# A change to a kernel

A Trainium2 kernel in raw Bass. Each change is traced through the code before it is run; then its result is given, and at the end why.

## The inputs

From the reference program:

~~~python
kernel_name = 'mk_decoder_postln_d1_seqx_r2_2adac8'
~~~

The reference program's inputs, by name, type and shape:

~~~text
x: float32 [16, 224, 512]
ctx_1024: float32 [16, 750, 512]
L0_attn_ln_gamma: float32 [512]
L0_attn_ln_beta: float32 [512]
L0_attn_w_qkv: float32 [512, 3072]
L0_attn_w_out: float32 [1024, 512]
L0_attn_log_temp: float32 [1]
L0_xattn_Wq: float32 [512, 512]
L0_xattn_bq: float32 [512]
L0_xattn_Wk: float32 [512, 512]
L0_xattn_bk: float32 [512]
L0_xattn_Wv: float32 [512, 512]
L0_xattn_bv: float32 [512]
L0_xattn_We: float32 [512, 512]
L0_xattn_be: float32 [512]
L0_ffn_ln1_weight: float32 [512]
L0_ffn_ln1_bias: float32 [512]
L0_ffn_ln2_weight: float32 [512]
L0_ffn_ln2_bias: float32 [512]
L0_ffn_qkv_weight: float32 [768, 512]
L0_ffn_proj_weight: float32 [512, 512]
L0_ffn_router_weight: float32 [512, 8]
L0_ffn_moe_w1: float32 [8, 512, 1024]
L0_ffn_moe_w2: float32 [8, 1024, 512]
~~~

## The kernel

This version passes the check below. Parts that the changes do not touch are left out, as marked.

~~~python
import math
from contextlib import ExitStack, contextmanager
import concourse.bass as bass
from concourse import mybir
F32 = mybir.dt.float32
BF16 = mybir.dt.bfloat16
I32 = mybir.dt.int32
U32 = mybir.dt.uint32
I16 = mybir.dt.int16
I8 = mybir.dt.int8
ALU = mybir.AluOpType
ACT = mybir.ActivationFunctionType
# ... lines 13 to 17 left out
P = 128
NB, NS, D = 16, 224, 512
T = NB * NS
TT = T // P
# ... lines 22 to 30 left out
LG = 4
# ... lines 32 to 35 left out
def phase(nc, prefix, *names):
    with ExitStack() as st:
        sems = [st.enter_context(nc.semaphore(f"{prefix}_{n}")) for n in names]
        yield sems
        with nc.Block(f"{prefix}_clear") as block:
            @block.gpsimd
            def _(pool):
                for s in sems:
                    pool.sem_clear(s)
# ... lines 45 to 59 left out
def decoder_kernel(nc, a, out):
    V, S, G, PE = nc.vector, nc.scalar, nc.gpsimd, nc.tensor
    ctx = ExitStack()
    with ctx:
# ... lines 64 to 103 left out
        E, FF = 8, 1024
# ... lines 105 to 192 left out
        def deviations(act, stat, var_done, std_done):
            act.wait_ge(var_done, 1)
            S.activation(stat[:, :, 1], stat[:, :, 0], ACT.Sqrt, bias=col("eps"), scale=1.0).then_inc(std_done, 1)
# ... lines 196 to 203 left out
        def normalised(prefix, rows, stat, then=None, measured=False):
            per = 1 if then is None else 1 + then.steps
            with phase(nc, prefix, "st", "ch", "var", "std") as (sts, chs, var_done, std_done), nc.Block() as block:
                @block.vector
                def _(dve):
                    if not measured:
                        statistics(dve, rows, stat, sts, chs, var_done, std_done)
                    with dve.Fori(0, TT // LG) as i:
                        ch = Chain(dve, chs, i * per + (0 if measured else 6))
                        tiles = [rows[:, bass.ts(i * LG + q, 1), :].rearrange("p a d -> p (a d)") for q in range(LG)]
# ... lines 214 to 511 left out
        with ExitStack() as st:
# ... lines 513 to 518 left out
            with phase(nc, "dq", "g0", "g1", "us", "mm", "fr", "ch", "lv", "ac", "ex", "rs", "s0", "s1") as (
# ... lines 520 to 535 left out
                def _(dve):
                    dve.sem_inc(bank_free, 2)
                    with dve.Fori(0, NB // 2) as pair:
                        i = pair * 2
                        for u in range(2):
                            dve.wait_ge(stored[u], pair * 16 + 16)
                            for hg in range(NG):
# ... lines 543 to 547 left out
                                raw = group_psum(hg).rearrange("p h (a n) -> p h a n", a=2)
# ... lines 549 to 616 left out
        with ExitStack() as st:
# ... lines 618 to 635 left out
            with phase(nc, "av", "l0", "l1", "sm", "ex", "ab", "tr", "at", "pv", "kp") as (
# ... lines 637 to 652 left out
                def _(act):
# ... lines 654 to 657 left out
                    def body(b, u, first):
# ... lines 659 to 672 left out
                def _(dve):
# ... lines 674 to 678 left out
                    def body(b, u, first):
# ... lines 680 to 699 left out
                def _(pe):
# ... lines 701 to 710 left out
                    def body(b, u, first):
# ... lines 712 to 813 left out
        r2_d = scratch("xattn_rows", (T, D))
# ... lines 815 to 822 left out
        be = sb("bias_e", [HALF, D], F32, L2)
# ... lines 824 to 901 left out
        with phase(nc, "x2", "c", "x", "y0", "y1", "yb", "cmm", "chi", "clo", "qmm", "qmv", "kmm", "kmv", "vmm", "vmv", "rmm", "rfr", "nmx", "tmm", "tmv",
# ... lines 903 to 931 left out
            def _(sp):
# ... lines 933 to 943 left out
                def body(b, before, u, more):
# ... lines 945 to 964 left out
            def _(pool):
                with pool.Fori(0, NB // 2) as pair:
                    for u in range(2):
# ... lines 968 to 970 left out
                        for g in range(NG2):
                            for t in range(TP):
# ... lines 973 to 975 left out
                                G.tensor_tensor(pair2[:, t, :, :], prob[:, t, :, 0:NS], prob[:, t, :, NS:2 * NS], ALU.add).then_inc(paired, 1)
            @block.tensor
            def _(pe):
# ... lines 979 to 984 left out
                def unit(kind, i, at, b, u):
                    if kind == M:
# ... lines 987 to 990 left out
                        last.then_inc(t_mm, 1)
                    elif kind == C:
                        if i == 0:
                            pe.wait_ge(ctx_in, b * 16 + 16)
                        if i == MT:
                            pe.wait_ge(x_in, b * 16 + 16)
# ... lines 997 to 1002 left out
                    elif kind == Q:
                        pe.wait_ge(c_rest, b * NC2 + NC2)
                        cols = slice(i * P, (i + 1) * P)
                        three(psum[:, at, 0:NS], lambda k: Wh["q"][:, k, cols], lambda k: Wl["q"][:, k, cols],
                              lambda k: x1T_h[:, k, :], lambda k: x1T_l[:, k, :]).then_inc(q_mm, 1)
                    elif kind == K:
# ... lines 1009 to 1011 left out
                        three(psum[:, at, 0:HC], lambda k: Wh["k"][:, k, cols], lambda k: Wl["k"][:, k, cols],
                              lambda k: ctxT_h[:, k, keys], lambda k: ctxT_l[:, k, keys]).then_inc(k_mm, 1)
                    elif kind == VV:
                        pe.wait_ge(c_rest, b * NC2 + MT)
                        keys = slice(i * MC, (i + 1) * MC)
                        three(psum[0:MC, at, :], lambda k: ctxT_h[:, k, keys], lambda k: ctxT_l[:, k, keys],
                              lambda k: Wh["v"][:, k, :], lambda k: Wl["v"][:, k, :]).then_inc(v_mm, 1)
# ... lines 1019 to 1023 left out
                def emptied(kind, i, b):
# ... lines 1025 to 1028 left out
                    elif kind == Q:
                        pe.wait_ge(q_moved, b * NG2 + (i + 1))
                    elif kind == K:
                        pe.wait_ge(k_moved, b * (2 * NG2) + (i + 1))
                    elif kind == VV:
                        pe.wait_ge(v_moved, b * MT + (i + 1))
                    else:
                        pe.wait_ge(o_read, b * 2 + (i + 1))
# ... lines 1037 to 1079 left out
                def body(b, u, first, last):
                    b_next, b_before = b + 1, b - 1 if not first else None
                    for g in range(NG2):
                        n = b * NG2 + g
                        more = not (last and g == NG2 - 1)
# ... lines 1085 to 1088 left out
                        def next_max(i):
                            if not more:
                                return
                            if i == 0:
                                pe.wait_ge(q_moved, n + 2)
                                pe.wait_ge(k_moved, n * 2 + 4)
# ... lines 1095 to 1108 left out
                        def next_values(t):
                            if t == 0:
                                pe.wait_ge(attended, n + 1)
                                if g == 0:
                                    pe.wait_ge(v_moved, b * MT + MT)
# ... lines 1114 to 1128 left out
                def first():
                    for i, (kind, j) in enumerate(FIRST):
                        if i >= 2:
                            emptied(*FIRST[i - 2], 0)
                        unit(kind, j, 4 + i % 2, 0, 0)
                    pe.wait_ge(v_moved, MT)
                    pe.wait_ge(q_moved, NG2)
                    pe.wait_ge(k_moved, 2 * NG2)
                    for i in range(4):
                        if i >= 1:
                            pe.wait_ge(r_free, i)
                        row_max(0, 0, 0, i)
                def final():
                    sums(NB * NG2 - 1, NG2 - 1, TP - 1)
                    for i in range(2):
                        if i == 0:
                            pe.wait_ge(o_read, 2 * NB - 2)
# ... lines 1146 to 1149 left out
            def _(act):
                def unit(kind, i, at, b, u):
                    if kind == M:
                        act.wait_ge(t_mm, b * NG2 + (i + 1))
# ... lines 1154 to 1159 left out
                    elif kind == Q:
                        act.wait_ge(q_mm, b * NG2 + (i + 1))
                        S.activation(qT[:, u, i, :], psum[:, at, 0:NS], ACT.Identity, bias=bias[:, 0, i:i + 1], scale=1.0).then_inc(q_moved, 1)
                    elif kind == K:
                        act.wait_ge(k_mm, b * (2 * NG2) + (i + 1))
                        S.activation(k_place(u, i), psum[:, at, 0:HC], ACT.Identity, bias=bias[:, 1, i // 2:i // 2 + 1], scale=1.0).then_inc(k_moved, 1)
                    elif kind == VV:
                        act.wait_ge(v_mm, b * MT + (i + 1))
                        S.copy(vR[:, u, i, :], psum[0:MC, at, :]).then_inc(v_moved, 1)
                def body(b, u, first, last):
# ... lines 1170 to 1184 left out
                def first():
                    for i, (kind, j) in enumerate(FIRST):
                        unit(kind, j, 4 + i % 2, 0, 0)
                loop(act, first, body, lambda: None)
            @block.vector
            def _(dve):
                PER = 4
                def unit(kind, i, at, b, u):
# ... lines 1193 to 1197 left out
                    elif kind == O:
# ... lines 1199 to 1201 left out
                        V.tensor_tensor(y2[:, u, i, :], psum[0:HALF, at, :], y2[:, u, i, :], ALU.add).then_inc(o_read, 1)
# ... lines 1203 to 1214 left out
                def body(b, u, first, last):
                    for g in range(NG2):
                        n = b * NG2 + g
                        more = not (last and g == NG2 - 1)
# ... lines 1219 to 1241 left out
                def first():
                    dve.sem_inc(av_mm, TP)
                    dve.sem_inc(sum_mm, TP)
                    dve.sem_inc(paired, TP)
                    dve.sem_inc(attended, 2)
                    for i, (kind, j) in enumerate(FIRST):
                        unit(kind, j, 4 + i % 2, 0, 0)
                    for i in range(4):
                        reduce_max(0, i)
                    combine(0, Chain(dve, dch))
# ... lines 1252 to 1273 left out
        NG3 = TT // LG
        QH = H3 // KV
        QR = P // KV
        RING = 4
        h1 = sb("h1", [P, TT, D], F32, L3a, "high")
        earlier_p = sb("ones_where_row_before", [P, P], F32, L3a)
        router = sb("router", [P, KC, E], F32, L3a)
        def by_rows(table, first, n):
            return table.rearrange("(s j g) d -> j s g d", s=NB, j=NJ)[:, :, first:first + n, :]
        def load_by_rows(eng, tile, table, first, n, sem):
            for j in range(NJ):
                eng.dma_start(tile[j * NB:(j + 1) * NB], by_rows(table, first, n)[j]).then_inc(sem, 16)
        with ExitStack() as st:
            amask = sb("minus_infinity_where_masked", [P, QR], F32, st)
            wb1 = sb("ln1_weight_bias", [P, 2, D], F32, st)
            wb2 = sb("ln2_weight_bias", [P, 2, D], F32, st)
# ... lines 1290 to 1293 left out
            dev3 = sb("deviations", [P, NG3 + 3, 3, LG], F32, st)
            rst3 = sb("inverse_deviations", [P, NG3 + 3, 3, LG], F32, st)
# ... lines 1296 to 1303 left out
            xr = sb("x_rows_then_base", [P, RING, LG, D], F32, st)
# ... lines 1305 to 1311 left out
            score, expo, raw, xT2 = (work[:, i, :] for i in range(4))
            raw = raw.rearrange("p (t d) -> p t d", t=LG)
            xT2 = xT2.rearrange("p (t k n) -> p t k n", t=LG, k=KC)
            flat = work[:, :, :].rearrange("p a b -> p (a b)")
            qkv_r = flat[0:96, 0:8 * D].rearrange("p (t d) -> p t d", t=8)
            prj_r = work[:, 2, :].rearrange("p (t d) -> p t d", t=KC)
            prj_p = work[:, 3, :].rearrange("p (t j c d) -> p t j c d", t=KC, j=QH, c=KV)
# ... lines 1319 to 1327 stand in the diff
                WN = 12
                units = [("W", 0, n) for n in range(WN)]
                def projections(g):
# ... lines 1331 to 1334 left out
                for g in range(NG3):
                    units += projections(g + 1) if g + 1 < NG3 else []
                    units += routed(g - 1) if g >= 1 else []
                    units += [("O", g, t) for t in range(LG)]
                units += routed(NG3 - 1)
                place = {u: n for n, u in enumerate(units)}
                def bank(*u):
                    return psum[:, 4 + place[u] % 4, :]
                def columns(n):
# ... lines 1344 to 1361 stand in the diff
                            load_by_rows(sp, xr[:, g % RING, :, :], r2_d, (g + RING) * LG, LG, x_in[g % RING])
                    sp.wait_ge(rows_out, 16 * NG3)
                @block.gpsimd
# ... lines 1365 to 1377 stand in the diff
                        if kind == "W":
                            pe.wait_ge(w_moved, i + 1)
                        elif kind == "X":
                            pe.wait_ge(xt_moved, g * LG + (i + 1))
                        elif kind == "Q":
                            pe.wait_ge(q_moved, g * QH + (i + 1))
                        elif kind == "K":
                            pe.wait_ge(k_moved, g + 1)
                        elif kind == "V":
                            pe.wait_ge(v_moved, g + 1)
# ... lines 1388 to 1391 left out
                        else:
                            pe.wait_ge(o_read, g * LG + (i + 1))
                    def bank_free(*u):
                        if place[u] >= 4:
                            emptied(*units[place[u] - 4])
                    def weights(n):
# ... lines 1398 to 1404 stand in the diff
                            if n < 8:
                                last = PE.transpose(to[:, k * 96:(k + 1) * 96], qkv_r[:, n, k * P:(k + 1) * P], ident[0:96, 0:96])
                            else:
                                last = PE.transpose(to[:, k * P:(k + 1) * P], prj_p[:, n - 8, k].rearrange("p c d -> p (c d)"), ident[:, :])
                        last.then_inc(w_mm, 1)
                    def project(g):
                        pe.wait_ge(ln_ready, g + 1)
                        for t in range(LG):
                            bank_free("X", g, t)
                            for k in range(KC):
                                last = PE.transpose(bank("X", g, t)[:, k * P:(k + 1) * P], lnx[:, t, k * P:(k + 1) * P], ident[:, :])
                            last.then_inc(xt_mm, 1)
                        pe.wait_ge(xt_moved, g * LG + LG)
                        pe.wait_ge(w_moved, WN)
                        for j in range(QH):
                            bank_free("Q", g, j)
                            for k in range(KC):
                                last = PE.matmul(bank("Q", g, j), wq3[:, k, j, :], lnT[:, k, :], start=(k == 0), stop=(k == KC - 1))
                            last.then_inc(q_mm, 1)
                        bank_free("K", g, 0)
                        for k in range(KC):
                            last = PE.matmul(bank("K", g, 0), wk3[:, k, :], lnT[:, k, :], start=(k == 0), stop=(k == KC - 1))
                        last.then_inc(k_mm, 1)
                        bank_free("V", g, 0)
                        for t in range(LG):
                            for k in range(KC):
                                last = PE.matmul(bank("V", g, 0)[:, t * P:(t + 1) * P], lnT[:, k, t * P:(t + 1) * P], wv3[:, k, :],
                                                 start=(k == 0), stop=(k == KC - 1))
                        last.then_inc(v_mm, 1)
                    def scores(g):
                        pe.wait_ge(q_moved, g * QH + QH)
                        pe.wait_ge(k_moved, g + 1)
# ... lines 1437 to 1445 left out
                    def values(g):
                        pe.wait_ge(et_ready, g + 1)
                        pe.wait_ge(v_moved, g + 1)
# ... lines 1449 to 1456 left out
                    def route(g):
                        pe.wait_ge(hn_ready, g + 1)
                        for t in range(LG):
                            bank_free("R", g, t)
                            for k in range(KC):
                                last = PE.transpose(bank("R", g, t)[:, k * P:(k + 1) * P], h1[:, g * LG + t, k * P:(k + 1) * P], ident[:, :])
                            last.then_inc(r_mm, 1)
                        bank_free("L", g, 0)
                        pe.wait_ge(wb_in, 16 * 5)
                        for t in range(LG):
                            pe.wait_ge(r_moved, g * LG + (t + 1))
                            for k in range(KC):
                                last = PE.matmul(bank("L", g, 0)[:, t * E:(t + 1) * E], xT2[:, t, k, :], router[:, k, :], start=(k == 0), stop=(k == KC - 1))
                        last.then_inc(l_mm, 1)
                    def out(g):
# ... lines 1472 to 1479 left out
                    project(0)
                    for g in range(NG3):
                        scores(g)
                        if g + 1 < NG3:
                            project(g + 1)
# ... lines 1485 to 1488 left out
                    route(NG3 - 1)
                @block.scalar
                def _(act):
                    def weights(n):
                        act.wait_ge(w_mm, n + 1)
# ... lines 1494 to 1505 left out
                        done.then_inc(w_moved, 1)
                    def deviations(n):
                        act.wait_ge(var_done, n + 1)
                        lo, hi = columns(n)
                        S.activation(dev3[:, n, lo:hi, :], var3[:, n, lo:hi, :], ACT.Sqrt).then_inc(std_done, 1)
                    def project(g):
                        for t in range(LG):
                            act.wait_ge(xt_mm, g * LG + (t + 1))
                            if g >= 1:
                                act.wait_ge(v_mm, g)
                            S.copy(lnT[:, :, t * P:(t + 1) * P], bank("X", g, t).rearrange("p (k n) -> p k n", k=KC)).then_inc(xt_moved, 1)
                    def queries_keys_values(g):
                        for j in range(QH):
                            act.wait_ge(q_mm, g * QH + (j + 1))
                            if g >= 1:
                                act.wait_ge(s_mm, g)
                            S.copy(q3[:, j, :], bank("Q", g, j)).then_inc(q_moved, 1)
                        act.wait_ge(k_mm, g + 1)
                        S.copy(k3[:, :], bank("K", g, 0)).then_inc(k_moved, 1)
                        act.wait_ge(v_mm, g + 1)
                        if g >= 2:
                            act.wait_ge(av_mm, g - 1)
                        S.copy(v3[:, g % 2, :, :], bank("V", g, 0).rearrange("p (t n) -> p t n", t=LG)).then_inc(v_moved, 1)
# ... lines 1529 to 1543 left out
                            S.copy(xT2[:, t, :, :], bank("R", g, t).rearrange("p (k n) -> p k n", k=KC)).then_inc(r_moved, 1)
                        act.wait_ge(l_mm, g + 1)
                        S.copy(logit[:, g * LG:(g + 1) * LG, :], bank("L", g, 0)[:, 0:LG * E].rearrange("p (t e) -> p t e", t=LG)).then_inc(l_moved, 1)
# ... lines 1547 to 1559 stand in the diff
                        attended(g)
                        if g >= 1:
                            route(g - 1)
                    deviations(NG3 + 2)
                    route(NG3 - 1)
                @block.vector
                def _(dve):
                    ch = Chain(dve, chs)
                    def constants():
                        dve.wait_ge(iota_done, 1)
                        ch.link(V.tensor_scalar(ids[:, 2:4, :], ids[:, 0:2, :], NB - 1, None, ALU.bitwise_and))
                        ch.link(V.tensor_scalar(ids[:, 0:2, :], ids[:, 0:2, :], 4, None, ALU.logical_shift_right))
                        ch.link(V.tensor_scalar(ids[:, 4, :], ids[:, 0, :], 1, None, ALU.bitwise_and))
                        ch.link(V.tensor_copy(idf, ids))
                        j_row, j_col, s_row, s_col, half_row = (idf[:, i, :] for i in range(5))
                        ch.link(V.scalar_tensor_tensor(rank_f[:, 0, :], s_row, float(NJ), j_row, ALU.mult, ALU.add))
                        ch.link(V.scalar_tensor_tensor(rank_f[:, 1, :], s_col, float(NJ), j_col, ALU.mult, ALU.add))
                        ch.link(V.tensor_scalar(earlier_p[:, :], rank_f[:, 1, :], rank_f[:, 0, 0:1], None, ALU.is_gt))
                        ch.link(V.tensor_scalar(amask[:, :], j_col[:, 0:QR], half_row[:, 0:1], None, ALU.is_equal))
                        ch.link(V.scalar_tensor_tensor(amask[:, :], s_col[:, 0:QR], s_row[:, 0:1], amask[:, :], ALU.is_ge, ALU.mult))
                        ch.link(V.tensor_scalar(amask[:, :], amask[:, :], 1.0, 1e30, ALU.subtract, ALU.mult))
                    def base_variances(g):
                        dve.wait_ge(x_in[g % RING], 16 * NJ * (g // RING + 1))
# ... lines 1583 to 1597 left out
                    def inverse(n):
                        lo, hi = columns(n)
                        dve.wait_ge(std_done, n + 1)
                        v, y, s = var3[:, n, lo:hi, :], rst3[:, n, lo:hi, :], step3[:, lo:hi, :]
                        ch.link(V.reciprocal(y, dev3[:, n, lo:hi, :]))
                        ch.link(V.tensor_tensor(s, y, y, ALU.mult))
                        ch.link(V.tensor_tensor(s, s, v, ALU.mult))
                        ch.link(V.tensor_scalar(s, s, -0.5, 1.5, ALU.mult, ALU.add))
                        ch.link(V.tensor_tensor(y, y, s, ALU.mult))
                    def normed(g):
                        if g == 0:
                            dve.wait_ge(wb_in, 32)
                        for t in range(LG):
                            x = xr[:, g % RING, t, :]
                            done = V.tensor_scalar(x, x, mv3[:, g, t, 0:1], rst3[:, g, 0, t:t + 1], ALU.subtract, ALU.mult)
                        ch.link(done)
                        if g >= 1:
                            dve.wait_ge(xt_mm, g * LG)
                        for t in range(LG):
                            done = V.scalar_tensor_tensor(lnx[:, t, :], xr[:, g % RING, t, :], rst3[:, g, 1, t:t + 1], wb1[:, 0, :], ALU.mult, ALU.mult)
                        ch.link(done)
                        V.tensor_tensor(lnx[:, :, :], lnx[:, :, :], wb1[:, 1, :].unsqueeze(1).broadcast_to([P, LG, D]), ALU.add).then_inc(ln_ready, 1)
# ... lines 1620 to 1629 left out
                    def probabilities(g):
                        dve.wait_ge(exp_done, g + 1)
                        rows = expo.rearrange("p (x k) -> p x k", k=QR)
                        ch.link(V.tensor_reduce(sum3[:, :], rows, axis=AX.X, op=ALU.add))
                        ch.link(V.reciprocal(inv3[:, :], sum3[:, :]))
                        ch.link(V.tensor_tensor(rows, rows, inv3[:, :].unsqueeze(2).broadcast_to([P, LG * H3, QR]), ALU.mult))
                        V.transpose(score, expo).then_inc(et_ready, 1)
                    def residual(g):
# ... lines 1638 to 1664 stand in the diff
                    for g in range(NG3):
                        if g >= 1:
                            ln2_variances(g - 1)
# ... lines 1668 to 1685 stand in the diff
            l8 = sb("logits_of_tiles", [P, LG, E], F32, st)
            e_id = sb("expert_ids", [P, E], F32, st)
            onehot = sb("expert_chosen", [P, TT * 2, E], F32, st)
# ... lines 1689 to 1693 left out
            r2 = sb("rank_of_choice", [P, 3, TT * 2], F32, st)
            e2 = sb("exp_of_difference", [P, 2, TT], F32, st)
            with phase(nc, "sl", "id", "tp", "df", "ex", "ch", "ready", "mm", "w", "tk") as (
                    ids_done, tp, diff, exp2_done, chs, counted, ranked, written, chain_top), nc.Block() as block:
                @block.gpsimd
                def _(pool):
                    G.iota(e_id[:, :], [[1, E]], base=0, channel_multiplier=0, allow_small_or_imprecise_dtypes=True).then_inc(ids_done, 1)
                    pool.wait_ge(written, 1)
                    for g in range(TT):
                        for k in range(2):
                            pool.indirect_dma_start(out=xs_d[:, :], out_offset=bass.IndirectOffsetOnAxis(ap=slot_w[:, g, k:k + 1], axis=0),
                                                    in_=h1[:, g, :], in_offset=None, bounds_check=SLOTS - 1,
# ... lines 1706 to 1716 left out
                def _(dve):
# ... lines 1718 to 1753 left out
                    ch.link(V.tensor_tensor(r2[:, 2, :], r2[:, 2, :], r2[:, 0, :], ALU.add))
                    ch.link(V.tensor_copy(slot_w[:, :, :].rearrange("p g k -> p (g k)"), r2[:, 2, :]))
# ... lines 1756 to 1760 left out
                    V.tensor_tensor(share[:, :, :].rearrange("p g k -> p (g k)"), share[:, :, :].rearrange("p g k -> p (g k)"), r2[:, 1, :], ALU.mult)
# ... lines 1762 to 1764 left out
        BT = 3
        BLOCKS = 3
        BR = BT * P
        NF = FF // P
        LAST = CAP - (BLOCKS - 1) * BR - (BT - 1) * P
        assert 0 < LAST <= P
        w1 = sb("w1", [P, KC, FF], F32, L4)
        w2 = sb("w2", [P, NF, D], F32, L4)
        w1h, w1l = (own("w1_" + n, [P, KC, FF], F32R, L4) for n in ("high", "rest"))
        w2h, w2l = (own("w2_" + n, [P, NF, D], F32R, L4) for n in ("high", "rest"))
        xg = sb("token_rows", [P, 2, BT, D], F32, L4)
        xTh, xTl = (own("tokens_T_" + n, [P, KC, BR], F32R, L4) for n in ("high", "rest"))
# ... lines 1777 to 1786 stand in the diff
                return LAST if q == BLOCKS - 1 and t == BT - 1 else P
            def block_rows(q):
                return sum(tile_rows(q, t) for t in range(BT))
            def loop4(eng, first, body):
                first()
                with eng.Fori(0, E // 2 - 1) as pair:
                    for v in range(2):
                        for q in range(BLOCKS):
                            body(pair * 2 + v, v, q, pair * (2 * BLOCKS) + (v * BLOCKS + q), (v * BLOCKS + q) % 2, True)
                for v in range(2):
                    for q in range(BLOCKS):
                        n = v * BLOCKS + q
                        body(E - 2 + v, v, q, (E - 2) * BLOCKS + n, n % 2, n < 2 * BLOCKS - 1)
            def two_count(b, u):
                return b * 16 + (32 if u == 0 else 16)
            def rows_of(table, e, q):
                of_expert = table.rearrange("(e c) d -> e c d", c=CAP)[bass.ds(e, 1)].rearrange("a c d -> (a c) d")
                at = q * BR
                split = at + (BT - 1) * P
                return (of_expert[at:split, :].rearrange("(t p) d -> p t d", p=P),
                        of_expert[split:split + tile_rows(q, BT - 1), :])
            @block.sync
            def _(sp):
                def load(e):
                    sp.wait_ge(w1_rest, e * KC)
                    sp.wait_ge(w2_rest, e * KC)
                    fence(sp)
# ... lines 1814 to 1820 stand in the diff
                    sp.dma_start(xg[0:tile_rows(q, BT - 1), u, BT - 1, :], rest).then_inc(g_in[u], 16)
# ... lines 1822 to 1828 stand in the diff
                    if more:
# ... lines 1830 to 1836 stand in the diff
                    sp.dma_start(rest, yr[0:tile_rows(q, BT - 1), u, BT - 1, :]).then_inc(stored[u], 16)
                loop4(sp, first, body)
                for s in stored:
# ... lines 1840 to 1855 stand in the diff
                        PE.matmul(to, wh(k), xh(k), start=(k == 0), stop=False)
                        PE.matmul(to, wh(k), xl(k), start=False, stop=False)
                        last = PE.matmul(to, wl(k), xh(k), start=False, stop=(k == n - 1))
                    return last
                def body(e, v, q, b, u, more):
                    pe.wait_ge(xT_high, BT * b + BT)
                    pe.wait_ge(xT_rest, BT * b + (BT + 2))
                    n = block_rows(q)
                    for f in range(NF):
                        pe.wait_ge(gelu_done, b * NF + f + 1)
                        def split_w1(k):
                            if q == 0 and f == 0:
                                pe.wait_ge(w1_rest, e * KC + k + 1)
# ... lines 1869 to 1881 stand in the diff
                        def split_g(f):
                            if t == 0:
                                pe.wait_ge(g_rest, b * NF + f + 1 + 2)
                                if q == 0 and f % 2 == 0:
# ... lines 1886 to 1896 stand in the diff
                return slice(t * P, t * P + tile_rows(q, t))
            @block.scalar
# ... lines 1899 to 1916 stand in the diff
                    if q == 0:
                        high_w2(e)
                    for f in range(NF):
                        act.wait_ge(f_mm, b * NF + f + 1)
# ... lines 1921 to 1927 stand in the diff
                        high_x((q + 1) % BLOCKS, b + 1)
                    if q == BLOCKS - 1 and more:
                        high_w1(e + 1)
                def first():
                    act.sem_inc(gelu_done, 3)
                    high_w1(0)
                    high_x(0, 0)
                loop4(act, first, body)
            @block.vector
            def _(dve):
                def rest_w1(e):
                    for k in range(KC):
                        dve.wait_ge(w1_high, e * KC + k + 1)
                        V.tensor_tensor(w1l[:, k, :], w1[:, k, :], w1h[:, k, :].bitcast(F32), ALU.subtract).then_inc(w1_rest, 1)
                def rest_w2(e):
                    for k in range(KC):
                        dve.wait_ge(w2_high, e * KC + k + 1)
                        V.tensor_tensor(w2l[:, 2 * k:2 * k + 2, :], w2[:, 2 * k:2 * k + 2, :], w2h[:, 2 * k:2 * k + 2, :].bitcast(F32),
                                        ALU.subtract).then_inc(w2_rest, 1)
                def rest_x(q, b):
                    for t in range(BT):
                        dve.wait_ge(xT_high, BT * b + t + 1)
                        cols = x_cols(q, t)
                        V.tensor_tensor(xTl[:, :, cols], x_psum(t, tile_rows(q, t)), xTh[:, :, cols].bitcast(F32), ALU.subtract).then_inc(xT_rest, 1)
                def body(e, v, q, b, u, more):
# ... lines 1953 to 1955 left out
                    for f in range(NF):
                        dve.wait_ge(g_high, b * NF + f + 1)
                        V.tensor_tensor(gTl[:, f, 0:n], gT[:, f % 2, 0:n], gTh[:, f, 0:n].bitcast(F32), ALU.subtract).then_inc(g_rest, 1)
                    if more:
                        rest_x((q + 1) % BLOCKS, b + 1)
                    if q == BLOCKS - 1 and more:
# ... lines 1962 to 1971 stand in the diff
                    rest_x(0, 0)
                loop4(dve, first, body)
        L4.close()
        with ExitStack() as st:
            AHEAD = 8
            NCH = TT // LG
# ... lines 1978 to 1982 left out
            with phase(nc, "cb", "us", "ch", "var", "std", "rdy", "nrm", "o", *[f"x{i}" for i in range(NCH)], *[f"g{i}" for i in range(AHEAD)]) as (
                    used, chs, var_done, std_done, scale_ready, normed, rows_out, *ins), nc.Block() as block:
                x_in, g_in = ins[:NCH], ins[NCH:]
# ... lines 1986 to 1988 left out
                def _(sp):
                    for i in range(NCH):
                        sp.dma_start(xf[:, chunk(i), :], base_d.rearrange("(p g) d -> p g d", p=P)[:, chunk(i), :]).then_inc(x_in[i], 16)
                    for i in range(NCH):
                        sp.wait_ge(normed, i + 1)
# ... lines 1994 to 1997 left out
                def _(pool):
                    for i in range(TT):
                        if i >= AHEAD:
                            pool.wait_ge(used, (i - AHEAD) // LG + 1)
                        for k in range(2):
                            pool.indirect_dma_start(out=yg[:, i % AHEAD, k, :], out_offset=None, in_=y_d[:, :],
                                                    in_offset=bass.IndirectOffsetOnAxis(ap=slot_r[:, i, k:k + 1], axis=0),
                                                    bounds_check=SLOTS - 1, oob_is_err=False).then_inc(g_in[i % AHEAD], 16)
                @block.vector
                def _(dve):
# ... lines 2008 to 2016 left out
                    for i in range(NCH):
                        tiles = range(i * LG, (i + 1) * LG)
                        dve.wait_ge(x_in[i], 16)
                        for t in tiles:
                            dve.wait_ge(g_in[t % AHEAD], 32 * (t // AHEAD + 1))
# ... lines 2022 to 2039 left out
                def _(act):
                    def normalise(i):
# ... lines 2042 to 2044 left out
                        done.then_inc(normed, 1)
# ... lines 2046 to 2064 left out
~~~

## The check

Each version is built for the chip and then run in the instruction-level simulator with its race detector on. The run must end, and the outputs must be finite and agree with the reference within bounds. A version can fail by a data race, a semaphore race, a deadlock, NaN or inf, wrong values, a read of memory that it has not written, or a refusal by the build. The simulator fills memory that was never written with NaN and refuses most reads of bytes that still belong to an earlier tile.

## Change 1, to the kernel above

~~~diff
--- before.py
+++ after.py
@@ -1319,9 +1319,9 @@
             ints = aoT[:, :, :, :].rearrange("p t j n -> p (t j) n")
             ids = ints[:, 0:5, :].bitcast(I32)
             idf, rank_f = ints[:, 5:10, :], ints[:, 10:12, :]
-            with phase(nc, "a3", "w", "pw", "io", "pp", "wm", "wv", *[f"x{i}" for i in range(RING)], "ln", "xm", "xv", "qm", "qv", "km", "kv", "vm", "vv",
+            with phase(nc, "a3", "w", "pr", "wb", "io", "pp", "wm", "wv", *[f"x{i}" for i in range(RING)], "ln", "xm", "xv", "qm", "qv", "km", "kv", "vm", "vv",
                        "sm", "sr", "ex", "et", "am", "av", "om", "or", "bd", "hn", "rm", "rv", "lm", "lv", "var", "std", "o", "ch", "cs") as (
-                    w_in, wb_in, iota_done, prj_ready, w_mm, w_moved, xi0, xi1, xi2, xi3, ln_ready, xt_mm, xt_moved, q_mm, q_moved, k_mm, k_moved, v_mm, v_moved,
+                    w_in, p_in, wb_in, iota_done, prj_ready, w_mm, w_moved, xi0, xi1, xi2, xi3, ln_ready, xt_mm, xt_moved, q_mm, q_moved, k_mm, k_moved, v_mm, v_moved,
                     s_mm, s_ready, exp_done, et_ready, av_mm, ao_moved, o_mm, o_read, base_done, hn_ready, r_mm, r_moved, l_mm, l_moved,
                     var_done, std_done, rows_out, chs, steps), nc.Block() as block:
                 x_in = (xi0, xi1, xi2, xi3)
@@ -1344,18 +1344,18 @@
                     return (0 if n < NG3 else 2, 3 if n >= 3 else 2)
                 @block.sync
                 def _(sp):
+                    load_by_rows(sp, xr[:, 0, :, :], r2_d, 0, LG, x_in[0])
                     sp.dma_start(qkv_r, a["L0_ffn_qkv_weight"].rearrange("(t p) n -> p t n", p=96)).then_inc(w_in, 16)
-                    load_by_rows(sp, xr[:, 0, :, :], r2_d, 0, LG, x_in[0])
-                    sp.dma_start(prj_r, a["L0_ffn_proj_weight"].rearrange("(t p) n -> p t n", p=P)).then_inc(w_in, 16)
                     for j, n in enumerate(("weight", "bias")):
                         sp.dma_start(wb1[:, j, :], a["L0_ffn_ln1_" + n].partition_broadcast(P)).then_inc(wb_in, 16)
+                    sp.dma_start(prj_r, a["L0_ffn_proj_weight"].rearrange("(t p) n -> p t n", p=P)).then_inc(p_in, 16)
                     for g in range(1, RING):
                         load_by_rows(sp, xr[:, g, :, :], r2_d, g * LG, LG, x_in[g])
                     for j, n in enumerate(("weight", "bias")):
                         sp.dma_start(wb2[:, j, :], a["L0_ffn_ln2_" + n].partition_broadcast(P)).then_inc(wb_in, 16)
                     sp.dma_start(router[:, :, :], a["L0_ffn_router_weight"].rearrange("(k p) e -> p k e", p=P)).then_inc(wb_in, 16)
                     for g in range(NG3):
-                        sp.wait_ge(base_done, g + 1)
+                        sp.wait_ge(base_done, g * LG + LG)
                         sp.dma_start(base_d.rearrange("(p g) d -> p g d", p=P)[:, g * LG:(g + 1) * LG, :], xr[:, g % RING, :, :]).then_inc(rows_out, 16)
                         if g + RING < NG3:
                             sp.wait_ge(rows_out, 16 * (g + 1))
@@ -1365,13 +1365,14 @@
                 def _(pool):
                     G.iota(ids[:, 0, :], [[0, P]], base=0, channel_multiplier=1)
                     G.iota(ids[:, 1, :], [[1, P]], base=0, channel_multiplier=0).then_inc(iota_done, 1)
-                    pool.wait_ge(w_in, 32)
+                    pool.wait_ge(p_in, 16)
                     for t in range(KC):
                         done = G.tensor_copy(prj_p[:, t], prj_r[:, t, :].rearrange("p (c j d) -> p j c d", c=KV, j=QH))
                     done.then_inc(prj_ready, 1)
                     for g in range(NG3):
-                        pool.wait_ge(o_read, LG * (g + 1))
-                        G.tensor_tensor(xr[:, g % RING, :, :], xr[:, g % RING, :, :], raw[:, :, :], ALU.add).then_inc(base_done, 1)
+                        for t in range(LG):
+                            pool.wait_ge(o_read, g * LG + (t + 1))
+                            G.tensor_tensor(xr[:, g % RING, t, :], xr[:, g % RING, t, :], raw[:, t, :], ALU.add).then_inc(base_done, 1)
                 @block.tensor
                 def _(pe):
                     def emptied(kind, g, i):
@@ -1398,7 +1399,7 @@
                         bank_free("W", 0, n)
                         to = bank("W", 0, n)
                         if n == 0:
-                            pe.wait_ge(w_in, 32)
+                            pe.wait_ge(w_in, 16)
                         if n == 8:
                             pe.wait_ge(prj_ready, 1)
                         for k in range(KC):
@@ -1547,13 +1548,13 @@
                     deviations(0)
                     for n in range(WN):
                         weights(n)
+                    project(0)
                     deviations(1)
-                    project(0)
                     queries_keys_values(0)
                     for g in range(NG3):
-                        deviations(g + 2)
                         if g + 1 < NG3:
                             project(g + 1)
+                        deviations(g + 2)
                         exps(g)
                         if g + 1 < NG3:
                             queries_keys_values(g + 1)
@@ -1638,27 +1639,28 @@
                         for t in range(LG):
                             dve.wait_ge(o_mm, g * LG + (t + 1))
                             if g >= 1:
-                                dve.wait_ge(base_done, g)
+                                dve.wait_ge(base_done, (g - 1) * LG + (t + 1))
                             V.tensor_tensor(raw[:, t, :], bank("O", g, t), xr[:, g % RING, t, :], ALU.add).then_inc(o_read, 1)
                             dve.wait_ge(o_read, g * LG + (t + 1))
                             done = V.bn_stats(parts3[:, 1, t, :], raw[:, t, :])
                         ch.link(done)
-                    def ln2(g):
+                    def ln2_centred(g):
                         if g == 0:
                             dve.wait_ge(wb_in, 16 * 5)
                         for t in range(LG):
                             done = V.scalar_tensor_tensor(h1[:, g * LG + t, :], raw[:, t, :], mh3[:, g, t, 0:1], wb2[:, 0, :], ALU.subtract, ALU.mult)
                         ch.link(done)
+                    def ln2_scaled(g):
                         for t in range(LG):
                             done = V.scalar_tensor_tensor(h1[:, g * LG + t, :], h1[:, g * LG + t, :], rst3[:, g + 3, 2, t:t + 1], wb2[:, 1, :], ALU.mult, ALU.add)
                         done.then_inc(hn_ready, 1)
                     base_variances(0)
                     dve.sem_inc(var_done, 1)
-                    constants()
+                    inverse(0)
+                    normed(0)
                     base_variances(1)
                     dve.sem_inc(var_done, 1)
-                    inverse(0)
-                    normed(0)
+                    constants()
                     inverse(1)
                     normed(1)
                     base_variances(2)
@@ -1668,18 +1670,21 @@
                         dve.sem_inc(var_done, 1)
                         shifted(g)
                         inverse(g + 2)
+                        if g >= 1:
+                            ln2_centred(g - 1)
+                        probabilities(g)
+                        if g >= 1:
+                            ln2_scaled(g - 1)
                         if g + 2 < NG3:
                             normed(g + 2)
-                        probabilities(g)
-                        if g >= 1:
-                            ln2(g - 1)
                         if g + 3 < NG3:
                             base_variances(g + 3)
                         residual(g)
                     ln2_variances(NG3 - 1)
                     dve.sem_inc(var_done, 1)
+                    ln2_centred(NG3 - 1)
                     inverse(NG3 + 2)
-                    ln2(NG3 - 1)
+                    ln2_scaled(NG3 - 1)
         with ExitStack() as st:
             m8 = sb("top8", [P, LG, 8], F32, st)
             i8 = sb("top8_index", [P, LG, 8], U32, st)
@@ -1777,10 +1782,10 @@
         gT = sb("gelu_T", [P, 2, BR], F32, L4)
         gTh, gTl = (own("gelu_T_" + n, [P, NF, BR], F32R, L4) for n in ("high", "rest"))
         yr = sb("expert_rows", [P, 2, BT, D], F32, L4)
-        with phase(nc, "mo", "w1", "w2", "u1", "u2", "h1", "h2", "r1", "r2", "g0", "g1", "xr", "tm", "th", "tr", "fm", "fd", "ge", "gh", "gr", "gu",
+        with phase(nc, "mo", "w1", "w2", "h1", "h2", "r1", "r2", "g0", "g1", "tm", "th", "tr", "fm", "ge", "gh", "gr",
                    "ym", "yv", "s0", "s1") as (
-                w1_in, w2_in, w1_used, w2_used, w1_high, w2_high, w1_rest, w2_rest, g_in0, g_in1, x_read, t_mm, xT_high, xT_rest,
-                f_mm, f_done, gelu_done, g_high, g_rest, g_used, y_mm, y_moved, st0, st1), nc.Block() as block:
+                w1_in, w2_in, w1_high, w2_high, w1_rest, w2_rest, g_in0, g_in1, t_mm, xT_high, xT_rest,
+                f_mm, gelu_done, g_high, g_rest, y_mm, y_moved, st0, st1), nc.Block() as block:
             g_in, stored = (g_in0, g_in1), (st0, st1)
             NBK = E * BLOCKS
             def tile_rows(q, t):
@@ -1814,7 +1819,7 @@
                     sp.dma_start(w1[:, :, :], a["L0_ffn_moe_w1"][bass.ds(e, 1)].rearrange("a (k p) f -> p (a k) f", p=P)).then_inc(w1_in, 16)
                     sp.dma_start(w2[:, :, :], a["L0_ffn_moe_w2"][bass.ds(e, 1)].rearrange("a (k p) f -> p (a k) f", p=P)).then_inc(w2_in, 16)
                 def tokens(e, q, b, u):
-                    sp.wait_ge(x_read, b + 1)
+                    sp.wait_ge(t_mm, b * BT + BT)
                     fence(sp)
                     whole, rest = rows_of(xs_d, e, q)
                     sp.dma_start(xg[:, u, 0:BT - 1, :], whole).then_inc(g_in[u], 16)
@@ -1822,7 +1827,6 @@
                 def first():
                     for s in stored:
                         sp.sem_inc(s, 32)
-                    sp.sem_inc(x_read, 2)
                     tokens(0, 0, 0, 0)
                     load(0)
                 def body(e, v, q, b, u, more):
@@ -1830,7 +1834,7 @@
                         tokens(e + 1 if q == BLOCKS - 1 else e, (q + 1) % BLOCKS, b + 1, 1 - u)
                     if q == 0 and not (isinstance(e, int) and e == E - 1):
                         load(e + 1)
-                    sp.wait_ge(y_moved, b * BT + BT)
+                    sp.wait_ge(y_moved, b * BT + (BT + 2))
                     fence(sp)
                     whole, rest = rows_of(y_d, e, q)
                     sp.dma_start(whole, yr[:, u, 0:BT - 1, :]).then_inc(stored[u], 16)
@@ -1840,16 +1844,15 @@
                     sp.wait_ge(s, 16 * NBK + 32)
             @block.tensor
             def _(pe):
-                def transposed(q, b, u):
-                    pe.wait_ge(g_in[u], two_count(b, u))
-                    for t in range(BT):
+                def transposed(q, b, u, tiles):
+                    if tiles[0] == 0:
+                        pe.wait_ge(g_in[u], two_count(b, u))
+                    for t in tiles:
                         pe.wait_ge(xT_rest, BT * b + t + 1)
                         n = tile_rows(q, t)
                         for k in range(KC):
                             last = PE.transpose(psum[:, t % 2, k * P:k * P + n], xg[0:n, u, t, k * P:(k + 1) * P], ident[0:n, 0:n])
                         last.then_inc(t_mm, 1)
-                    pe.wait_ge(t_mm, BT * b + BT)
-                    pe.sem_inc(x_read, 1)
                 def three(to, wh, wl, xh, xl, n, before_k):
                     for k in range(n):
                         before_k(k)
@@ -1869,13 +1872,11 @@
                         cols = slice(f * P, (f + 1) * P)
                         three(psum[:, 2 + f % 3, 0:n], lambda k: w1h[:, k, cols], lambda k: w1l[:, k, cols],
                               lambda k: xTh[:, k, 0:n], lambda k: xTl[:, k, 0:n], KC, split_w1).then_inc(f_mm, 1)
-                    pe.wait_ge(f_mm, b * NF + NF)
-                    pe.sem_inc(f_done, 1)
-                    if q == BLOCKS - 1:
-                        pe.sem_inc(w1_used, 1)
                     if more:
-                        transposed((q + 1) % BLOCKS, b + 1, 1 - u)
+                        transposed((q + 1) % BLOCKS, b + 1, 1 - u, (0, 1))
                     for t in range(BT):
+                        if more and t == 1:
+                            transposed((q + 1) % BLOCKS, b + 1, 1 - u, (2,))
                         pe.wait_ge(y_moved, b * BT + t)
                         n = tile_rows(q, t)
                         rows = slice(t * P, t * P + n)
@@ -1886,11 +1887,11 @@
                                     pe.wait_ge(w2_rest, e * KC + f // 2 + 1)
                         three(psum[0:n, 5 + t, :], lambda f: gTh[:, f, rows], lambda f: gTl[:, f, rows],
                               lambda f: w2h[:, f, :], lambda f: w2l[:, f, :], NF, split_g).then_inc(y_mm, 1)
-                    pe.wait_ge(y_mm, BT * b + BT)
-                    pe.sem_inc(g_used, 1)
-                    if q == BLOCKS - 1:
-                        pe.sem_inc(w2_used, 1)
-                loop4(pe, lambda: transposed(0, 0, 0), body)
+                def first():
+                    pe.sem_inc(t_mm, BT)
+                    pe.sem_inc(y_mm, BT)
+                    transposed(0, 0, 0, range(BT))
+                loop4(pe, first, body)
             def x_psum(t, n):
                 return psum[:, t % 2, :].rearrange("p (k n) -> p k n", k=KC)[:, :, 0:n]
             def x_cols(q, t):
@@ -1899,18 +1900,20 @@
             def _(act):
                 def high_w1(e):
                     act.wait_ge(w1_in, e * 16 + 16)
-                    act.wait_ge(w1_used, e)
+                    if not (isinstance(e, int) and e == 0):
+                        act.wait_ge(f_mm, e * (BLOCKS * NF))
                     for k in range(KC):
                         S.copy(w1h[:, k, :], w1[:, k, :]).then_inc(w1_high, 1)
                 def high_w2(e):
                     act.wait_ge(w2_in, e * 16 + 16)
-                    act.wait_ge(w2_used, e)
+                    act.wait_ge(y_mm, e * (BLOCKS * BT) + BT)
                     for k in range(KC):
                         S.copy(w2h[:, 2 * k:2 * k + 2, :], w2[:, 2 * k:2 * k + 2, :]).then_inc(w2_high, 1)
                 def high_x(q, b):
-                    act.wait_ge(f_done, b)
+                    if not (isinstance(b, int) and b == 0):
+                        act.wait_ge(f_mm, b * NF)
                     for t in range(BT):
-                        act.wait_ge(t_mm, BT * b + t + 1)
+                        act.wait_ge(t_mm, b * BT + (t + 1 + BT))
                         S.copy(xTh[:, :, x_cols(q, t)], x_psum(t, tile_rows(q, t))).then_inc(xT_high, 1)
                 def body(e, v, q, b, u, more):
                     n = block_rows(q)
@@ -1921,7 +1924,7 @@
                         act.wait_ge(g_rest, b * NF + f + 1)
                         S.activation(gT[:, f % 2, 0:n], psum[:, 2 + f % 3, 0:n], ACT.Gelu_apprx_tanh).then_inc(gelu_done, 1)
                         if f == 0:
-                            act.wait_ge(g_used, b)
+                            act.wait_ge(y_mm, b * BT + BT)
                         act.wait_ge(gelu_done, b * NF + f + 1 + 3)
                         S.copy(gTh[:, f, 0:n], gT[:, f % 2, 0:n]).then_inc(g_high, 1)
                     if more:
@@ -1962,10 +1965,11 @@
                         rest_w1(e + 1)
                     dve.wait_ge(stored[u], two_count(b, u))
                     for t in range(BT):
-                        dve.wait_ge(y_mm, BT * b + t + 1)
+                        dve.wait_ge(y_mm, b * BT + (t + 1 + BT))
                         n = tile_rows(q, t)
                         V.tensor_copy(yr[0:n, u, t, :], psum[0:n, 5 + t, :]).then_inc(y_moved, 1)
                 def first():
+                    dve.sem_inc(y_moved, 2)
                     dve.sem_inc(xT_rest, 2)
                     dve.sem_inc(g_rest, 2)
                     rest_w1(0)
~~~

### Trace

1. Hunks, in order.
 - a3 names: "w" splits into "w" and "pr", adding `p_in`.
 - a3 sync: x group 0 is loaded first, `prj_r` signals `p_in`, and the base store waits for `base_done` at g*LG+LG.
 - a3 pool: waits `p_in` 16. The base add runs per tile t on `xr` and `raw`, with one `base_done` each.
 - a3 PE: `w_in` 16.
 - a3 ACT: `deviations` moves after `project`.
 - a3 DVE: per-tile `base_done` wait, `ln2` split in two, `constants` later, `normed(g + 2)` later.
 - mo names: five semaphores removed.
 - mo SP: `tokens` waits on `t_mm`, and the store waits `y_moved` +2.
 - mo PE: `transposed` takes a tile list, seeds are added, self-waits go.
 - mo ACT: waits on `f_mm`, `y_mm` and an offset `t_mm`.
 - mo DVE: offset `y_mm`, and `y_moved` seeded by 2.

2. Name counts. In a3 both lists gain one entry in second place ("pr", `p_in`). In mo the names are w1 w2 h1 h2 r1 r2 g0 g1 (8), tm th tr (11), fm ge gh gr (15), ym yv s0 s1 (19). The targets are likewise 8, 3, 4 and 4, which is 19. They line up.

3. Weights. Does any reader of `prj_r` lose its wait? Pool waits `p_in` 16 before `prj_p`, and PE tiles n>=8 wait `prj_ready`. Tiles n<8 read only `qkv_r`, the single DMA on `w_in`, so 16 is its full count. The Trainium skill's DMA page says only the full 16 means the data has landed, and both waits ask for that.

4. Base add. For g=0, t=0, DVE writes raw[0] and raises `o_read` to 1. Pool waits for 1, then reads raw[0] and writes xr slot 0, tile 0. The DVE read of that xr tile is the same instruction that raised `o_read`. Can residual(1) overwrite raw[0] early? It waits `base_done >= 0*4+1`, which is Pool's add 0. For t=3 it waits 4. A middle g=5, t=2 waits 4*4+3=19, the add of group 4 tile 2. `bn_stats` and Pool both only read raw. SP waits 4g+4 before storing all four tiles. The adds touch disjoint tiles, so no Pool instruction depends on its Pool neighbour.

5. DVE start. `inverse(0)` needs `std_done` 1. ACT's `deviations(0)` stands before its weights and needs `var_done` 1, raised after `base_variances(0)`. `normed(0)` raises `ln_ready` to 1. PE transposes, ACT `project(0)` copies, then `deviations(1)` gives `std_done` 2. `inverse(1)` comes after all of these, so there is no cycle. `normed(1)` waits `xt_mm` 4 before it overwrites `lnx`.

6. `constants` uses `aoT` storage. Could the attention output reach it first? That output needs values(0), which waits `et_ready` 1, raised by probabilities(0) on DVE after `constants`. The masks also precede `shifted(0)`. Closed.

7. ACT loop: project(g+1) now stands before deviations(g+2), while DVE blocks in inverse(g+2). Does project(g+1) need DVE work past that? It needs PE project(g+1), hence `ln_ready` g+2. normed(g+1) ran in DVE trip g-1, or before the loop for g=0. Its X banks are freed by O(g-1, t), read by residual(g-1) in the preceding trip. For g=0 they are freed by the Q/K/V copies made before the loop. PE scores(g) needs q and k moved earlier. Parts of `scores` are left out. `shifted(g)` stands before `inverse(g + 2)`, so exps(g) is not held up by this either. No loop of waits appears.

8. ln2 split. For ln2_scaled(g-1), `rst3[:, g+2, 2]` is made by inverse(g+2) earlier in the same trip. `mh3` comes from ln2_variances(g-1) at the top, before `ln2_centred`. The centred write is linked and `probabilities` separates the halves. raw is overwritten only in residual(g), last in the trip. The tail runs variances, centred, inverse(NG3+2), scaled, with the same dependencies. normed(g+2) waits xt_mm (g+2)*4 from PE project(g+1), which precedes route(g-1) by the unit order, and its `ln_ready` is next needed in the following trip.

9. mo tokens. `t_mm` starts at 3. tokens(0) waits 3. tokens(b+1) waits 3b+6, so blocks 0..b are transposed. The buffer's previous user was b-1, so this is stricter than needed. Does it stall? transposed(b) runs in PE body b-1, or in `first`, and depends on loads already issued. No.

10. Transpose banks are t%2, so 0, 1, 0. For the next block's t=0 the wait `xT_rest` 3(b+1)+1, less seed 2, covers only tile 1 of block b, yet bank 0 was last filled by tile 2. Is that open? PE body b begins with `xT_rest` 3b+5, meaning all three rests of block b, so it closes. For t=2 the wait 3(b+1)+3 covers the new tile 0's rest.

11. Splitting off tile 2: PE holds y tile 1 until the new tile 0 is split. DVE reaches rest_x after g_rest, and ACT high_x needs `f_mm` 8(b+1) and `t_mm`. Neither needs a y matmul of this block. y tile 0 needs the `g_rest` values already produced. DVE then waits for tile 2, which PE issues after y tile 0, without waiting for y tile 0 to be evacuated. It closes.

12. y banks 5+t. PE waits `y_moved >= 3b+t`, which with seed 2 is 3b+t-2 copies, exactly tile t of block b-1. At b=0 the waits are 0, 1 and 2, met by the seed. At b=1, t=0 it is 3, one copy. At b=23, t=2 it is 71, so 69 copies. DVE waits 3b+t+4 with seed 3, which is y matmul 3b+t+1. SP waits 3b+5, all three copies.

13. Removed PE self-waits and what replaced them. `f_done` becomes `f_mm >= b*8` in high_x, all of blocks below b. `w1_used` becomes `f_mm >= 24e`. `w2_used` becomes `y_mm >= 9e+3`, and `g_used` becomes `y_mm >= 3b+3`, both with seed 3. All are exact. The Trainium skill's TensorE page says MATMULs complete in program order, so the last increment covers the earlier ones. The skipped zero waits guard nothing.

14. Hidden-bank reuse. f=0 of a new block takes bank 2, last used by f=6, while the `gelu_done` wait covers f=5 only. PE first waits `xT_high` 3b+3, and ACT raises that after waiting for its own gelus. Closed.

15. Every seed comes from the engine that makes the later increments of its semaphore, ahead of them, so thresholds are met in one order. The riskiest new access is the y matmul into bank 5+t under the relaxed `y_moved` count, closed by `dve.sem_inc(y_moved, 2)` with exact arithmetic. No fault was found. The remaining risk lies in unprinted lines, and a pass is forecast.

Verdict before the run: it passes the check (chance of passing: 87 in 100).

### Result

The version failed with a semaphore race.

~~~text
SemaphoreRace: SP (I-10200) increments semaphore 246:a3_wb from 32 to 48 and is not ordered after DVE (I-12654)'s wait for it >= 32, which can be met by SP (I-10173) (incremented it to 16), SP (I-10174) (incremented it to 32) and also by SP (I-10174) (incremented it to 32) and this update: on hardware the wait may pass after either.
~~~

## Trying a fix

The message sets SP's increment of `a3_wb` from 32 to 48 against DVE's wait for 32. That wait is `dve.wait_ge(wb_in, 32)` in `normed(0)`, meant for the two `wb1` DMAs. SP then issues the `wb2` weight DMA on the same semaphore with no wait, so its 16 can stand in for those of a `wb1` DMA that has not landed. The count 32 then does not show that both rows of `wb1` are there. The change set this off by moving `inverse(0)` and `normed(0)` ahead of `base_variances(1)` and `constants()`: DVE's wait now comes before the later increments. A repair has to order those three DMAs after the counted pair. One SP wait before the `wb2` loop does so, keeps the new DVE order and the total of 80, and needs no further name. `w_in` and `p_in` carry one DMA each, so neither has this slip.

~~~diff
--- before.py
+++ after.py
@@ -1352,4 +1352,5 @@
                     for g in range(1, RING):
                         load_by_rows(sp, xr[:, g, :, :], r2_d, g * LG, LG, x_in[g])
+                    sp.wait_ge(wb_in, 32)
                     for j, n in enumerate(("weight", "bias")):
                         sp.dma_start(wb2[:, j, :], a["L0_ffn_ln2_" + n].partition_broadcast(P)).then_inc(wb_in, 16)
~~~

When SP passes its wait, only the two `wb1` DMAs have been issued on `wb_in`, so 32 is their full count. The increments to 48, 64 and 80 are then ordered after the ones that DVE counts. No cycle arises: the pair needs nothing after it, and the first x groups are already issued. The waits for `16 * 5` keep their total. The remaining risk is a second fault in the reordered a3 or mo phases that this one hid. Chance of passing: 80 in 100.

The patched version passed the check.

The pass confirms that ordering SP's three later loads behind the `wb1` pair removes the race, and that no other fault in the change trips the check; the patched version was not run on a chip. It cures the fault: only two loads can make up 32. It gives up overlap, since the `wb2` and `router` loads can no longer be in flight with `wb1`. The try's "DVE's wait now comes before the later increments" is too strong: the code leaves them unordered. So is "A repair has to order those three DMAs after the counted pair": ordering them after DVE's wait, or giving them a semaphore of their own, would also do. No other printed wait needs mending.

## Why change 1 failed

The deciding rule is that of a wait for at least a count: an increment that it does not count but that can stand in for one it does must be ordered after the wait or after the increments it counts, unless the waiter already knows those to have landed. In the passing kernel `base_variances(1)` came first, and its `x_in[1]` loads are issued after `wb1`; likely the checker took `wb1` as finished there.

A chip could be harmed (not run): the Trainium skill's DMA page says loads in flight on one semaphore can fill a count early, so `wb1` might be read stale. The page also gives no first-in, first-out completion per issuing engine, so whether the old order protected `wb1` there depends on how each load is spread over the DMA engines.

The trace in hindsight. Step 5 went wrong. It says "`normed(0)` raises `ln_ready` to 1" and tests the order around it only for a cycle, without opening the function's first wait, `dve.wait_ge(wb_in, 32)`. Step 3 applied the full-count test to `w_in` and `p_in` but not to `wb_in`, whose waits are 32 and `16 * 5`. Step 15 checked that "thresholds are met in one order" for the seeded semaphores only, and placed the riskiest access in the y matmuls. Its "The remaining risk lies in unprinted lines" was false: the fault stood in printed lines.

Listing the waits that moved away from in front of `normed(0)`, the one on `x_in[1]` among them, would have exposed the gap.

The counts recomputed in steps 2, 9, 12 and 14 hold.

To carry over. When a change moves a wait on a partial count of a semaphore shared by several DMAs, list the later increments already free to arrive and the waits that used to stand before it; require that the threshold be the full count of everything that can be in flight, or that the later DMAs be issued only after the counted ones have landed or after the wait has passed, or that the waiter already knows the counted ones to have landed.
